# A change to a kernel

A Trainium2 kernel in raw Bass. Each change is traced through the code before it is run; then its result is given, and at the end why.

## The inputs

The reference program's inputs, by name, type and shape:

~~~text
L0_attn_x: float32 [16, 256, 128]
L0_attn_phazor_init_re: float32 [128]
L0_attn_phazor_init_im: float32 [128]
L0_attn_phazor_angle: float32 [128]
L0_attn_ln_minus_ln_phazor_abs: float32 [128]
L0_attn_last_conv_re: float32 [128]
L0_attn_last_conv_im: float32 [128]
L0_attn_ln_phazor_scale: float32 [128]
L0_ffn_router: float32 [128, 8]
L0_ffn_experts_gate: float32 [8, 128, 64]
L0_ffn_experts_up: float32 [8, 128, 64]
L0_ffn_experts_down: float32 [8, 64, 128]
L0_ffn_shared_gate: float32 [128, 128]
L0_ffn_shared_up: float32 [128, 128]
L0_ffn_shared_down: float32 [128, 128]
L1_attn_gamma: float32 [128]
L1_attn_w_q: float32 [128, 1024]
L1_attn_w_kv: float32 [128, 2048]
L1_attn_null_kv: float32 [16, 4, 64]
L1_attn_q_scale: float32 [64]
L1_attn_k_scale: float32 [64]
L1_attn_w_out: float32 [1024, 128]
L1_ffn_router_w: float32 [128, 4]
L1_ffn_router_b: float32 [4]
L1_ffn_load_balancer: float32 [4]
L1_ffn_sw_w1: float32 [128, 512]
L1_ffn_sw_w3: float32 [128, 512]
L1_ffn_sw_w2: float32 [512, 128]
L1_ffn_me_eq_w: float32 [128, 128]
L1_ffn_me_eq_b: float32 [128]
L1_ffn_me_wv: float32 [128, 128]
L1_ffn_me_bv: float32 [128]
L1_ffn_me_wo: float32 [128, 128]
L1_ffn_me_bo: float32 [128]
L1_ffn_me_c1w: float32 [128, 256]
L1_ffn_me_c1b: float32 [256]
L1_ffn_me_c2w: float32 [256, 128]
L1_ffn_me_c2b: float32 [128]
L1_ffn_ce_syn_w: float32 [128, 128]
L1_ffn_ce_syn_b: float32 [128]
L1_ffn_ce_wv: float32 [128, 128]
L1_ffn_ce_bv: float32 [128]
L1_ffn_ce_wo: float32 [128, 128]
L1_ffn_ce_bo: float32 [128]
L1_ffn_ce_n1g: float32 [128]
L1_ffn_ce_n1b: float32 [128]
L1_ffn_ce_f1w: float32 [128, 256]
L1_ffn_ce_f1b: float32 [256]
L1_ffn_ce_f2w: float32 [256, 128]
L1_ffn_ce_f2b: float32 [128]
L1_ffn_ce_n2g: float32 [128]
L1_ffn_ce_n2b: float32 [128]
L1_ffn_ce_gen_w: float32 [128, 128]
L1_ffn_ce_gen_b: float32 [128]
L1_ffn_ml_w1: float32 [128, 512]
L1_ffn_ml_b1: float32 [512]
L1_ffn_ml_w2: float32 [512, 128]
L1_ffn_ml_b2: float32 [128]
~~~

## The kernel

This version passes the check below. Parts that the changes do not touch are left out, as marked.

~~~python
from contextlib import ExitStack
import numpy as np
from concourse import mybir
F32 = mybir.dt.float32
F32R = mybir.dt.float32r
I32 = mybir.dt.int32
U32 = mybir.dt.uint32
ALU = mybir.AluOpType
ACT = mybir.ActivationFunctionType
AX_X = mybir.AxisListType.X
P = 128
EPS = 1e-5
TWO_PI = 6.283185307179586
# ... lines 14 to 23 left out
a_mix.9 l_u.3 a_scores.6 a_mix.10 l_hg.3 l_hu.3 a_oT.4 l_c.3 a_mix.11 l_g.4 a_scores.7 a_mix.12 l_hg.4 l_hc.3
a_mix.13 l_u.4 l_hu.4 a_oT.5 a_mix.14 l_down.0 a_mix.15 l_down.1 a_oT.6 a_oT.7 a_oT.8 l_dstats l_end l_down.2 l_astats l_down.3
# ... lines 26 to 35 stand in the diff
    def __init__(self, sem, per):
        self.sem, self.per = sem, per
    def at(self, g, n=None):
        return g * self.per + (self.per if n is None else n)
class Norm:
    def __init__(self, sb, signal, name, more=0, twice=False):
# ... lines 42 to 45 left out
        self.steps = signal(name + "_steps", 13 + more)
        self.rooted = signal(name + "_rooted", 1)
        self.scale, self.add = (1.0 + EPS, EPS * EPS) if twice else (1.0, EPS)
def program(nc, a, out):
    x = a["L0_attn_x"]
    B, L, D = x.shape
    SEQ = 2
    G = B // SEQ
    T = SEQ * L // P
    N = T * P
    H, DH, NULLS = 16, 64, 2
    E0 = a["L0_ffn_router"].shape[1]
    HID0 = a["L0_ffn_experts_gate"].shape[2] * E0
    J0 = HID0 // P
    I1 = a["L1_ffn_sw_w1"].shape[1]
    J1 = I1 // P
    E1 = a["L1_ffn_router_w"].shape[1]
    assert D == P and L == 2 * P and T == 4 and N == 512 and E0 == 8 and G >= 4
    start = 2.0 ** (-2.0 ** (-1.0))
    SLOPES = [start * start ** i for i in range(H)]
    MID = P // 2 - 1
    STEEP = 2
    LOW = 32
    with ExitStack() as ctx:
        def sb(name, shape, dt=F32):
            return ctx.enter_context(nc.sbuf_tensor(name, shape, dt))
        def sem(name):
            return ctx.enter_context(nc.semaphore(name))
        def signal(name, per):
            return Signal(sem(name), per)
        bank = [ctx.enter_context(nc.psum_tensor(f"bank{i}", [P, 512], F32)) for i in range(8)]
# ... lines 77 to 83 left out
        ident = sb("ident", [P, P])
        causal = sb("causal", [P, P])
# ... lines 86 to 92 stand in the diff
        conv_b = sb("conv_b", [P, L])
        conv_c = sb("conv_c", [P, L])
        decay_row = sb("decay_row", [P, N])
        vec = sb("vec", [P, 40])
        slope = sb("slope", [P, H])
        bias_k0 = sb("bias_k0", [P, H])
        bias_k0b = sb("bias_k0b", [P, STEEP])
        bias_k1 = sb("bias_k1", [P, H])
        bias_null = sb("bias_null", [P, T, H, NULLS])
        qk_scale = sb("qk_scale", [P, 1])
        w0_router = split_weight("w0_router", E0)
        w0_gate = split_weight("w0_gate", HID0 + P)
        w0_up = split_weight("w0_up", HID0 + P)
        w0_down = sb("w0_down", [P, J0 + 1, P])
        w_q = split_weight("w_q", H * DH)
        w_kv = split_weight("w_kv", 2 * H * DH)
        w_out = sb("w_out", [P, H * DH // P, P])
        w_nk = split_weight("w_nk", H * NULLS)
        w_nv = sb("w_nv", [H * NULLS, P])
        w1_router = sb("w1_router", [P, 8])
        b1_router = sb("b1_router", [P, 8])
        w_sw1 = sb("w_sw1", [P, I1])
        w_sw3 = sb("w_sw3", [P, I1])
        w_sw2 = sb("w_sw2", [P, J1, P])
        w_me = sb("w_me", [P, 2 * P])
        w_c2 = sb("w_c2", [P, 2, P])
        w_ce = sb("w_ce", [P, P])
        w_f1 = sb("w_f1", [P, 2 * P])
        w_f2 = sb("w_f2", [P, 2, P])
        w_gen = sb("w_gen", [P, P])
# ... lines 123 to 129 left out
        row_res = sb("row_res", [P, P])
        row_out = sb("row_out", [P, E1, P])
        xin = sb("xin", [P, T, D])
# ... lines 133 to 156 left out
        coef0 = sb("coef0", [LOW + E0, N], F32R)
# ... lines 158 to 164 left out
        val_flat = sb("val", [P, T * H * (DH + 1) + P - DH - 1])
        val = val_flat[:, 0:T * H * (DH + 1)].rearrange("p (t h d) -> p t h d", t=T, h=H)
# ... lines 167 to 171 left out
        mixed = sb("mixed", [P, T, H * DH])
# ... lines 173 to 198 left out
        col = {n: vec[:, i:i + 1] for i, n in enumerate(vlist)}
        c1b = vec[:, 26:28]
        f1b = vec[:, 28:30]
        nk_rows = mixed[0:32, 0, 0:64]
        nv_rows = mixed[0:32, 0, 64:128]
        qs_row = mixed[0:32, 0, 128:192]
# ... lines 205 to 207 left out
        nv_z = mixed[0:32, 0, 448:576]
        par_i = sb("par_i", [32, 2], I32)
        par = mixed[0:32, 0, 576:578]
        nk_ss = mixed[0:32, 0, 578:580]
        nk_zT = mixed[:, 0, 640:672]
        nv_zT = mixed[:, 0, 672:704]
        nv_pad = mixed[:, 1, 0:256].rearrange("p (c r) -> p c r", c=8)
        me_raw = [mixed[:, 2, 128 * i:128 * i + 128] for i in range(3)]
        me_c1 = mixed[:, 2, 384:640]
        me_p1 = mixed[:, 2, 640:896]
        me_p2 = mixed[:, 3, 0:256]
        ce_raw = [mixed[:, 3, 256 + 128 * i:384 + 128 * i] for i in range(3)]
        ce_v2 = mixed[:, 3, 640:768]
        time = kT[:, 0, 0:L + 1]
# ... lines 222 to 224 left out
        rpow = kT[:, 4, 0:L + 1]
        part_a = kT[:, 5, 0:L + 1]
        part_b = kT[:, 6, 0:L + 1]
        wT = [kT[:, 7, 128 * i:128 * i + 128] for i in range(4)] + [qT[:, 7, 128 * i:128 * i + 128] for i in range(3)]
        wqT = qT[:, 0:2, :].rearrange("p a (c n) -> p (a c) n", n=P)
        colb = [qT[:, 2, 128 * i:128 * i + 128] for i in range(3)]
        row_tmp = [qT[:, 3, 128 * i:128 * i + 128] for i in range(4)]
        lb_row = qT[:, 4, 0:8]
        w0_gate_raw = unit_flat[:, 0:HID0 + P]
        w0_up_raw = unit_flat[:, HID0 + P:2 * (HID0 + P)]
        w0_router_raw = unit_flat[:, 2 * (HID0 + P):2 * (HID0 + P) + E0]
        w_q_raw = unit_flat[:, 5 * N:5 * N + H * DH]
# ... lines 237 to 242 stand in the diff
        loaded3 = sem("loaded3")
        made = sem("made")
        pool_made = sem("pool_made")
# ... lines 246 to 254 stand in the diff
        all_set = sem("all_set")
        dve_passed = sem("dve_passed")
        pool_passed = sem("pool_passed")
        x_loaded = signal("x_loaded", 16)
        stored = signal("stored", 16)
        n_x = Norm(sb, signal, "n_x")
        n_y = Norm(sb, signal, "n_y", more=1)
# ... lines 262 to 276 left out
        def use(kind, t=0, k=0):
            return ring.index((kind, t, k))
        l_turned = signal("l_turned", 3)
        l_conv = signal("l_conv", 6)
# ... lines 281 to 283 left out
        l_pick = signal("l_pick", 10 + 2 * T)
        l_coefd = signal("l_coefd", 1)
        l_exp = signal("l_exp", 1)
        l_g = signal("l_g", J0 + 1)
        l_u = signal("l_u", J0 + 1)
        l_c = signal("l_c", J0)
        l_tanh = signal("l_tanh", J0 + 1)
        l_hg = signal("l_hg", J0 + 1)
        l_hu = signal("l_hu", J0 + 1)
        l_hc = signal("l_hc", J0)
        l_down = signal("l_down", T)
# ... lines 295 to 337 left out
        f_e = signal("f_e", T)
        f_bias = signal("f_bias", 5)
# ... lines 340 to 347 stand in the diff
            for name, *rest in S:
                if name.lower() in steps:
# ... lines 350 to 362 left out
        def first(g):
            return known(g) and g == 0
        xv = x.rearrange("(g s) (b p) d -> g p (s b) d", s=SEQ, p=P)
        ov = out.rearrange("(g s) (b p) d -> g p (s b) d", s=SEQ, p=P)
        column = lambda v: v.rearrange("(p a) -> p a", a=1)
# ... lines 368 to 431 stand in the diff
                load_x(i + 2)
                store(i - 1)
# ... lines 434 to 436 left out
            sp.wait_ge(stored.sem, stored.at(G))
        @block.gpsimd
        def _(pool):
            n = [0]
# ... lines 441 to 491 stand in the diff
                                       conv[:, 2 + k, :].rearrange("p (s t) -> p s t", s=SEQ),
                                       w[:].unsqueeze(1).to_broadcast([P, SEQ, L]), ALU.mult).then_inc(l_gain.sem, 1)
            def keep_x2(g):
                if not first(g):
                    pool.wait_ge(n_o.steps.sem, n_o.steps.at(g - 1))
                pool.wait_ge(n_d.steps.sem, n_d.steps.at(g))
                pool.sem_inc(pool_passed, 1)
# ... lines 499 to 516 left out
            def weigh_biases(g):
# ... lines 518 to 522 left out
                for e in range(1, E1):
                    if e == E1 - 1:
                        pool.wait_ge(f_bias.sem, f_bias.at(g, e))
                    pool.tensor_tensor(terms[e - 1], row_out[:, e, :].unsqueeze(1).to_broadcast([P, T, D]),
                                       pick1[:, 0, :, e:e + 1].to_broadcast([P, T, D]), ALU.mult).then_inc(f_bias.sem, 1)
                    if e > 1:
# ... lines 529 to 535 stand in the diff
                "f_bias": weigh_biases, "f_end_stats": root(n_f),
            })
        @block.scalar
        def _(act):
            n = [0]
# ... lines 541 to 558 stand in the diff
                made_by(act.activation(nv_zT, bank[0][:, 32:64], ACT.Copy))
                for i in range(2):
                    made_by(act.activation(wT[4 + i], bank[0][:, 128 * (i + 1):128 * (i + 2)], ACT.Copy))
                for k in range(2):
                    act.wait_ge(pe_made, k + 2)
                    made_by(act.activation(wqT[:, 4 * k:4 * k + 4, :], bank[1 + k][:].rearrange("p (c n) -> p c n", n=P), ACT.Copy))
                act.wait_ge(pe_made, 4)
                for i in range(3):
                    made_by(act.activation(wT[i], bank[7][:, 128 * i:128 * i + 128], ACT.Copy))
            def s_fold1():
                act.wait_ge(pe_made, 6)
                made_by(act.activation(me_p1, bank[1][:, 0:256], ACT.Copy))
            def s_fold2():
                act.wait_ge(pe_made, 7)
                made_by(act.activation(me_p2, bank[1][:, 256:512], ACT.Copy))
            def s_fold3():
# ... lines 575 to 666 left out
            def f_ce_apply(g):
                act.wait_ge(f_ce.sem, f_ce.at(g, 2))
                act.activation(ce_T, bank[6][:], ACT.Copy).then_inc(f_cec.sem, 1)
# ... lines 670 to 672 left out
            def f_ce2_apply(g):
# ... lines 674 to 679 stand in the diff
                "a_scores": score_exps, "a_ot": out_cols,
# ... lines 681 to 684 left out
        def _(dve):
            n = [0]
            def link(i):
                n[0] += 1
                i.then_inc(made, 1)
                dve.wait_ge(made, n[0])
            def split(w, full):
                link(V.tensor_copy(w.hi, full))
                link(V.tensor_tensor(w.lo, full, w.hi.bitcast(F32), ALU.subtract))
            V = nc.vector
            def s_phase():
                dve.wait_ge(act_made, 1)
                link(V.tensor_tensor(col["z"], col["decay"], col["scale"], ALU.mult))
# ... lines 698 to 704 stand in the diff
                    link(V.tensor_scalar(turns, frac, ROUND, None, ALU.add))
# ... lines 706 to 715 stand in the diff
                link(V.tensor_scalar(conv_a[:], part_a[:, 0:L], col["gate"], None, ALU.mult))
# ... lines 717 to 804 stand in the diff
                for t in range(T):
                    V.bn_stats(norm.six[:, t, :], tile(t)).then_inc(s.sem, 1)
                dve.wait_ge(s.sem, s.at(g, 4))
                dve.sem_inc(dve_passed, 1)
# ... lines 809 to 811 left out
                V.tensor_scalar(norm.var[:], norm.mv[:, :, 1], norm.scale, norm.add, ALU.mult, ALU.add).then_inc(s.sem, 1)
            def apply(norm, g, dst, tile):
                dve.wait_ge(norm.rooted.sem, norm.rooted.at(g))
                for t in range(T):
                    V.tensor_scalar(dst[:, t, :], tile(t), norm.mv[:, t, 0:1], norm.rstd[:, t:t + 1],
                                    ALU.subtract, ALU.mult).then_inc(norm.steps.sem, 1)
            def add_residual(norm, g, dst, normed, res):
# ... lines 819 to 829 stand in the diff
                                    bank[7][:].rearrange("p (s t) -> p s t", s=SEQ),
                                    w[:, 0:L].unsqueeze(1).to_broadcast([P, SEQ, L]), ALU.mult).then_inc(l_conv.sem, 1)
                for k in range(2):
                    dve.wait_ge(l_conv.sem, l_conv.at(g, 1 + k))
                    V.tensor_tensor_scan(conv[:, 2 + k, :], decay_row[:], conv[:, k, :], 0.0, ALU.mult, ALU.add).then_inc(l_conv.sem, 1)
            def e_sum(g):
# ... lines 836 to 841 left out
            def l_turn2(g):
                dve.wait_ge(l_turned.sem, l_turned.at(g, 2))
                stats(n_y, g, lambda t: bank[3][:, t * P:(t + 1) * P])
            def l_res(g):
# ... lines 846 to 1038 left out
            def f_end(g):
                apply(n_f, g, x4m, lambda t: x4m[:, t, :])
# ... lines 1041 to 1048 stand in the diff
                "a_null": a_null, "a_ss": a_sums, "a_u": a_units,
                "a_nexp": a_nexp_, "a_mix": a_mixes, "a_o": a_out_, "a_end": a_end,
# ... lines 1051 to 1055 left out
        def _(pe):
            mm = nc.tensor.matmul
            def mm3(dst, left, right):
                mm(dst, left.hi, right.hi, start=True, stop=False)
                mm(dst, left.hi, right.lo, start=False, stop=False)
                return mm(dst, left.lo, right.hi, start=False, stop=True)
            def turn(dst, src):
# ... lines 1063 to 1080 stand in the diff
            def s_fold1():
                pe.wait_ge(act_made, 14)
                mm(bank[7][:, 3 * P:], wT[5], ce_raw[2], start=True, stop=True).then_inc(pe_made, 1)
                mm(bank[1][:, 0:2 * P], wT[2], me_c1, start=True, stop=True).then_inc(pe_made, 1)
            def s_fold2():
                pe.wait_ge(act_made, 15)
                mm(bank[1][:, 2 * P:], wT[1], me_p1, start=True, stop=True).then_inc(pe_made, 1)
            def s_fold3():
                pe.wait_ge(act_made, 16)
                mm(bank[2][:, 0:2 * P], wT[0], me_p2, start=True, stop=True).then_inc(pe_made, 1)
# ... lines 1091 to 1096 stand in the diff
                mm(bank[0][:, 2 * P:3 * P], colb[2], w_gen[:], start=True, stop=True)
                for j in range(2):
# ... lines 1099 to 1109 left out
            def s_split():
                pe.wait_ge(all_set, 1)
            def e_turn1(g):
# ... lines 1113 to 1365 left out
~~~

## The check

Each version is built for the chip and then run in the instruction-level simulator with its race detector on. The run must end, and the outputs must be finite and agree with the reference within bounds. A version can fail by a data race, a semaphore race, a deadlock, NaN or inf, wrong values, a read of memory that it has not written, or a refusal by the build. The simulator fills memory that was never written with NaN and refuses most reads of bytes that still belong to an earlier tile.

## Change 1, to the kernel above

~~~diff
--- before.py
+++ after.py
@@ -26,10 +26,10 @@
 l_aapply a_o a_out l_x l_xl a_end
 """
 PROLOGUE = """
-e_stats s_phase e_apply s_conv e_turn1 e_scan s_w0 e_sum l_turn2 s_alibi l_res s_scale s_raw s_turn l_norm
-l_turn3 l_route l_pick l_exp l_coef l_cT s_fold1 l_g.0 s_pad s_fold2 l_hg.0 s_v2 l_u.0 s_fold3 l_c.0 s_fold4
-l_hu.0 l_g.1 l_g.2 l_hc.0 l_hg.1 s_bias l_u.1 l_c.1 l_hu.1 l_hc.1 E_stats l_c.2 l_hg.2 l_u.2 l_hu.2 l_hg.3 l_g.3
-l_u.3 E_apply l_hc.2 s_split l_c.3 l_hu.3 l_g.4 l_hc.3 l_hg.4 l_u.4 l_hu.4 E_turn1 E_scan l_down.0 l_down.1
+s_phase e_stats s_decay e_apply e_turn1 e_scan s_sel s_conv s_last e_sum s_w0 l_turn2 s_slopes s_fill s_alibi s_scale s_colb s_raw l_res l_norm
+l_turn3 l_route s_turn l_pick l_exp l_coef l_cT s_fold1 l_g.0 s_pad s_fold2 l_hg.0 s_v2 l_u.0 s_fold3 l_c.0 s_fold4
+l_hu.0 l_g.1 l_g.2 l_hc.0 l_hg.1 s_kvlo s_bias l_u.1 l_c.1 l_hu.1 l_hc.1 E_stats l_c.2 l_hg.2 l_u.2 l_hu.2 l_hg.3 l_g.3
+l_u.3 s_qlo E_apply l_hc.2 s_split l_c.3 l_hu.3 l_g.4 l_hc.3 l_hg.4 l_u.4 l_hu.4 E_turn1 E_scan l_down.0 l_down.1
 l_down.2 l_down.3 l_dstats l_end l_astats E_sum l_aapply l_xl l_x
 """
 class Signal:
@@ -86,7 +86,6 @@
         expert_no = sb("expert_no", [P, 4, 8])
         minus_half = sb("minus_half", [P, 16])
         sel = sb("sel", [LOW + E0, HID0], F32R)
-        part_no = sb("part_no", [P, 1])
         cos_t = sb("cos_t", [P, L + 1])
         sin_t = sb("sin_t", [P, L + 1])
         conv_a = sb("conv_a", [P, L])
@@ -237,6 +236,7 @@
         w_kv_raw = square[:].rearrange("p k n -> p (k n)")
         sel_f = qT[0:LOW + E0, 5, :]
         zraw = sb("zraw", [P, 4])
+        x0_loaded = sem("x0_loaded")
         loaded0 = sem("loaded0")
         loaded1 = sem("loaded1")
         loaded2 = sem("loaded2")
@@ -246,9 +246,18 @@
         act_made = sem("act_made")
         pe_made = sem("pe_made")
         z_made = sem("z_made")
+        conv_set = sem("conv_set")
         phase_made = sem("phase_made")
+        w0_rounded = sem("w0_rounded")
+        w0_rest = sem("w0_rest")
         w0_made = sem("w0_made")
+        alibi_made = sem("alibi_made")
+        wq_scaled = sem("wq_scaled")
+        qkv_rounded = sem("qkv_rounded")
+        f_scaled = sem("f_scaled")
+        colb_made = sem("colb_made")
         nk_summed = sem("nk_summed")
+        nk_rooted = sem("nk_rooted")
         raw_made = sem("raw_made")
         pad_made = sem("pad_made")
         v2_made = sem("v2_made")
@@ -340,8 +349,10 @@
         f_eb = signal("f_eb", E1 * T)
         def rows3(ap):
             return ap.rearrange("p (t d) -> p t d", t=T)
-        LOADS2, LOADS3 = 25, 25
-        POOL_MADE = 10 + H + 5 + 6
+        POOL_TIME, POOL_IDENT = 1, 4
+        POOL_SEL = POOL_IDENT + 7
+        POOL_SLOPE = POOL_SEL + 6 + H
+        POOL_FILLED = POOL_SLOPE + 8
         ACT_MADE = 17
         block = ctx.enter_context(nc.Block())
         def play(steps, S, **group):
@@ -368,64 +379,60 @@
         columns = lambda v: v.rearrange("(c p) -> p c", p=P)
         row = lambda v, n=P: v.partition_broadcast(n)
         nkv = a["L1_attn_null_kv"].rearrange("h (n two) d -> (h n) two d", two=2)
-        loads = [
+        loads2 = [
             (w_q_raw, a["L1_attn_w_q"]), (w_kv_raw, a["L1_attn_w_kv"]),
-            (w_out[:], a["L1_attn_w_out"].rearrange("(c p) d -> p c d", p=P)),
             (col["gamma"], column(a["L1_attn_gamma"])),
             (vec[0:64, 14:15], column(a["L1_attn_q_scale"])), (vec[64:128, 14:15], column(a["L1_attn_q_scale"])),
             (vec[0:64, 15:16], column(a["L1_attn_k_scale"])), (vec[64:128, 15:16], column(a["L1_attn_k_scale"])),
             (qs_row, row(a["L1_attn_q_scale"], 32)), (ks_row, row(a["L1_attn_k_scale"], 32)),
             (nk_rows, nkv[:, 0, :]), (nv_rows, nkv[:, 1, :]),
+            (ce_raw[0], a["L1_ffn_ce_syn_w"]), (ce_raw[1], a["L1_ffn_ce_wv"]), (ce_raw[2], a["L1_ffn_ce_wo"]),
+            (me_raw[0], a["L1_ffn_me_eq_w"]), (me_raw[1], a["L1_ffn_me_wv"]), (me_raw[2], a["L1_ffn_me_wo"]),
+            (me_c1, a["L1_ffn_me_c1w"]),
+            (col["eq_b"], column(a["L1_ffn_me_eq_b"])), (col["me_bv"], column(a["L1_ffn_me_bv"])),
+            (col["me_bo"], column(a["L1_ffn_me_bo"])),
+            (col["syn_b"], column(a["L1_ffn_ce_syn_b"])), (col["ce_bv"], column(a["L1_ffn_ce_bv"])),
+            (col["n1b"], column(a["L1_ffn_ce_n1b"])), (col["n2b"], column(a["L1_ffn_ce_n2b"])),
+            (w_f1[:], a["L1_ffn_ce_f1w"]), (w_gen[:], a["L1_ffn_ce_gen_w"]),
+            (w_out[:], a["L1_attn_w_out"].rearrange("(c p) d -> p c d", p=P)),
+        ]
+        loads3 = [
             (w1_router[:, 0:E1], a["L1_ffn_router_w"]),
             (b1_router[:, 0:E1], row(a["L1_ffn_router_b"])), (lb_row[:, 0:E1], row(a["L1_ffn_load_balancer"])),
-            (w_sw1[:], a["L1_ffn_sw_w1"]), (w_sw3[:], a["L1_ffn_sw_w3"]),
-            (w_sw2[:], a["L1_ffn_sw_w2"].rearrange("(c p) d -> p c d", p=P)),
-            (me_raw[0], a["L1_ffn_me_eq_w"]), (me_raw[1], a["L1_ffn_me_wv"]), (me_raw[2], a["L1_ffn_me_wo"]),
-            (me_c1, a["L1_ffn_me_c1w"]), (w_c2[:], a["L1_ffn_me_c2w"].rearrange("(c p) d -> p c d", p=P)),
-            (col["eq_b"], column(a["L1_ffn_me_eq_b"])), (col["me_bv"], column(a["L1_ffn_me_bv"])),
-            (col["me_bo"], column(a["L1_ffn_me_bo"])), (c1b, columns(a["L1_ffn_me_c1b"])),
-            (ce_raw[0], a["L1_ffn_ce_syn_w"]), (ce_raw[1], a["L1_ffn_ce_wv"]), (ce_raw[2], a["L1_ffn_ce_wo"]),
-            (col["syn_b"], column(a["L1_ffn_ce_syn_b"])), (col["ce_bv"], column(a["L1_ffn_ce_bv"])),
+            (c1b, columns(a["L1_ffn_me_c1b"])),
             (row_tmp[0], row(a["L1_ffn_ce_bo"])), (row_tmp[1], row(a["L1_ffn_ce_f2b"])),
             (row_tmp[2], row(a["L1_ffn_ce_gen_b"])), (row_tmp[3], row(a["L1_ffn_ce_n1b"])),
             (row_g1[:], row(a["L1_ffn_ce_n1g"])),
-            (col["n1g"], column(a["L1_ffn_ce_n1g"])), (col["n1b"], column(a["L1_ffn_ce_n1b"])),
-            (col["n2g"], column(a["L1_ffn_ce_n2g"])), (col["n2b"], column(a["L1_ffn_ce_n2b"])),
-            (w_f1[:], a["L1_ffn_ce_f1w"]), (w_f2[:], a["L1_ffn_ce_f2w"].rearrange("(c p) d -> p c d", p=P)),
-            (f1b, columns(a["L1_ffn_ce_f1b"])), (w_gen[:], a["L1_ffn_ce_gen_w"]),
+            (col["n1g"], column(a["L1_ffn_ce_n1g"])), (col["n2g"], column(a["L1_ffn_ce_n2g"])),
+            (f1b, columns(a["L1_ffn_ce_f1b"])),
+            (w_sw1[:], a["L1_ffn_sw_w1"]), (w_sw3[:], a["L1_ffn_sw_w3"]),
+            (w_sw2[:], a["L1_ffn_sw_w2"].rearrange("(c p) d -> p c d", p=P)),
+            (w_c2[:], a["L1_ffn_me_c2w"].rearrange("(c p) d -> p c d", p=P)),
+            (w_f2[:], a["L1_ffn_ce_f2w"].rearrange("(c p) d -> p c d", p=P)),
             (w_ml1[:], a["L1_ffn_ml_w1"]), (w_ml2[:], a["L1_ffn_ml_w2"].rearrange("(c p) d -> p c d", p=P)),
             (b_ml[:], columns(a["L1_ffn_ml_b1"])),
             (row_out[:, 1, :], row(a["L1_ffn_me_c2b"])), (row_out[:, 3, :], row(a["L1_ffn_ml_b2"])),
         ]
-        assert len(loads) == LOADS2 + LOADS3
+        LOADS2, LOADS3 = len(loads2), len(loads3)
         @block.sync
         def _(sp):
             def load_x(g):
-                if not first(g):
-                    sp.wait_ge(n_y.steps.sem, n_y.steps.at(g - 1))
+                sp.wait_ge(n_y.steps.sem, n_y.steps.at(g - 1))
                 sp.dma_start(xin[:], xv[g]).then_inc(x_loaded.sem, 16)
             def store(g):
                 sp.wait_ge(n_f.steps.sem, n_f.steps.at(g))
                 sp.dma_start(ov[g], x4[:]).then_inc(stored.sem, 16)
             sp.sem_inc(stored.sem, stored.per)
-            load_x(0)
-            for name, v in (("lnabs", "L0_attn_ln_minus_ln_phazor_abs"), ("angle", "L0_attn_phazor_angle"),
-                            ("scale", "L0_attn_ln_phazor_scale"), ("init_re", "L0_attn_phazor_init_re"),
+            sp.sem_inc(x_loaded.sem, x_loaded.per)
+            for name, v in (("lnabs", "L0_attn_ln_minus_ln_phazor_abs"), ("scale", "L0_attn_ln_phazor_scale"),
+                            ("angle", "L0_attn_phazor_angle"), ("init_re", "L0_attn_phazor_init_re"),
                             ("init_im", "L0_attn_phazor_init_im"), ("last_re", "L0_attn_last_conv_re"),
                             ("last_im", "L0_attn_last_conv_im")):
                 sp.dma_start(col[name], column(a[v])).then_inc(loaded0, 16)
-            for dst, src in (
-                (w0_router_raw, a["L0_ffn_router"]),
-                (w0_gate_raw[:, 0:HID0].rearrange("p (e d) -> p e d", e=E0), a["L0_ffn_experts_gate"].rearrange("e h d -> h e d")),
-                (w0_up_raw[:, 0:HID0].rearrange("p (e d) -> p e d", e=E0), a["L0_ffn_experts_up"].rearrange("e h d -> h e d")),
-                (w0_gate_raw[:, HID0:], a["L0_ffn_shared_gate"]),
-                (w0_up_raw[:, HID0:], a["L0_ffn_shared_up"]),
-                (w0_down[:, 0:J0, :], a["L0_ffn_experts_down"].rearrange("e d h -> (e d) h").rearrange("(j p) h -> p j h", p=P)),
-                (w0_down[:, J0, :], a["L0_ffn_shared_down"]),
-            ):
-                sp.dma_start(dst, src).then_inc(loaded1, 16)
-            for dst, src in loads[0::2]:
+            for dst, src in loads2:
                 sp.dma_start(dst, src, allow_slow_non_contiguous=True).then_inc(loaded2, 16)
+            for dst, src in loads3:
+                sp.dma_start(dst, src, allow_slow_non_contiguous=True).then_inc(loaded3, 16)
             load_x(1)
             load_x(2)
             for i in range(1, G - 2):
@@ -441,51 +448,65 @@
             def made_by(i):
                 n[0] += 1
                 i.then_inc(pool_made, 1)
+            made_by(pool.iota(time, pattern=[[1, L + 1]], base=0, channel_multiplier=0, allow_small_or_imprecise_dtypes=True))
             made_by(pool.memset(ident[:], 0.0))
-            made_by(pool.memset(causal[:], 1.0))
-            made_by(pool.memset(sel_f, 0.0))
-            pool.wait_ge(pool_made, n[0])
-            for r in range(2):
-                made_by(pool.memset(sel_f[LOW * r:LOW * r + E0, :], 1.0))
-                pool.wait_ge(pool_made, n[0])
-            made_by(pool.iota(time, pattern=[[1, L + 1]], base=0, channel_multiplier=0, allow_small_or_imprecise_dtypes=True))
-            made_by(pool.iota(expert_no[:].rearrange("p t e -> p (t e)"), pattern=[[0, T], [1, 8]], base=0, channel_multiplier=0, allow_small_or_imprecise_dtypes=True))
-            made_by(pool.iota(part_no[:], pattern=[[0, 1]], base=0, channel_multiplier=1, allow_small_or_imprecise_dtypes=True))
-            made_by(pool.iota(par_i[:], pattern=[[0, 2]], base=0, channel_multiplier=1))
             made_by(pool.memset(minus_half[:], -0.5))
-            for h in range(H):
-                made_by(pool.memset(slope[:, h:h + 1], SLOPES[h]))
-            made_by(pool.memset(val_flat[:], 1.0))
-            made_by(pool.memset(nv_pad, 0.0))
-            made_by(pool.memset(w1_router[:, E1:8], 0.0))
-            made_by(pool.memset(b1_router[:, E1:8], -1e30))
-            made_by(pool.memset(row_out[:, 0, :], 0.0))
             pool.wait_ge(pool_made, n[0])
             made_by(pool.affine_select(out=ident[:], in_=ident[:], compare_op=ALU.not_equal, fill=1.0, base=0,
                                        pattern=[[-1, P]], channel_multiplier=1))
-            made_by(pool.affine_select(out=causal[:], in_=causal[:], compare_op=ALU.is_ge, fill=0.0, base=0,
-                                       pattern=[[1, P]], channel_multiplier=-1))
-            for r in range(2):
-                sel_r = sel_f[LOW * r:LOW * r + E0, :]
-                made_by(pool.affine_select(out=sel_r, in_=sel_r, compare_op=ALU.is_ge, fill=0.0, base=0,
-                                           pattern=[[1, HID0]], channel_multiplier=-(HID0 // E0)))
+            assert n[0] == POOL_IDENT
+            def s_sel():
+                made_by(pool.memset(sel_f, 0.0))
+                for r in range(2):
+                    pool.wait_ge(pool_made, n[0])
+                    made_by(pool.memset(sel_f[LOW * r:LOW * r + E0, :], 1.0))
+                for r in range(2):
+                    sel_r = sel_f[LOW * r:LOW * r + E0, :]
+                    pool.wait_ge(pool_made, n[0])
+                    made_by(pool.affine_select(out=sel_r, in_=sel_r, compare_op=ALU.is_ge, fill=0.0, base=0,
+                                               pattern=[[1, HID0]], channel_multiplier=-(HID0 // E0)))
+                for r in range(2):
+                    sel_r = sel_f[LOW * r:LOW * r + E0, :]
+                    pool.wait_ge(pool_made, n[0])
+                    made_by(pool.affine_select(out=sel_r, in_=sel_r, compare_op=ALU.is_ge, fill=0.0, base=HID0 // E0 - 1,
+                                               pattern=[[-1, HID0]], channel_multiplier=HID0 // E0))
+                assert n[0] == POOL_SEL
+            def s_slopes():
+                made_by(pool.iota(expert_no[:].rearrange("p t e -> p (t e)"), pattern=[[0, T], [1, 8]], base=0, channel_multiplier=0, allow_small_or_imprecise_dtypes=True))
+                made_by(pool.iota(par_i[:], pattern=[[0, 2]], base=0, channel_multiplier=1))
+                for i, start in enumerate((-MID, -(MID + P), -(P - 1), 1)):
+                    made_by(pool.iota(zraw[:, i:i + 1], pattern=[[0, 1]], base=start, channel_multiplier=1, allow_small_or_imprecise_dtypes=True))
+                for h in range(H):
+                    made_by(pool.memset(slope[:, h:h + 1], SLOPES[h]))
+                assert n[0] == POOL_SLOPE
+            def s_fill():
+                made_by(pool.memset(causal[:], 1.0))
+                made_by(pool.memset(val[:, :, :, DH:DH + 1], 1.0))
+                made_by(pool.memset(val_flat[:, T * H * (DH + 1):], 1.0))
+                made_by(pool.memset(nv_pad, 0.0))
+                made_by(pool.memset(w1_router[:, E1:8], 0.0))
+                made_by(pool.memset(b1_router[:, E1:8], -1e30))
+                made_by(pool.memset(row_out[:, 0, :], 0.0))
                 pool.wait_ge(pool_made, n[0])
-            pool.wait_ge(pool_made, n[0])
-            for r in range(2):
-                sel_r = sel_f[LOW * r:LOW * r + E0, :]
-                made_by(pool.affine_select(out=sel_r, in_=sel_r, compare_op=ALU.is_ge, fill=0.0, base=HID0 // E0 - 1,
-                                           pattern=[[-1, HID0]], channel_multiplier=HID0 // E0))
+                made_by(pool.affine_select(out=causal[:], in_=causal[:], compare_op=ALU.is_ge, fill=0.0, base=0,
+                                           pattern=[[1, P]], channel_multiplier=-1))
+                assert n[0] == POOL_FILLED
                 pool.wait_ge(pool_made, n[0])
-            assert n[0] == POOL_MADE
+            def s_colb():
+                pool.wait_ge(loaded2, 16 * LOADS2)
+                for i, name in enumerate(("syn_b", "ce_bv", "n2b")):
+                    pool.tensor_copy(colb[i], col[name].to_broadcast([P, P])).then_inc(colb_made, 1)
             def null_norms():
                 pool.wait_ge(nk_summed, 1)
-                pool.tensor_tensor(nk_ss[:, 1:2], nk_ss[:, 0:1], minus_half[0:32, 0:1], ALU.pow).then_inc(pool_made, 1)
+                pool.tensor_tensor(nk_ss[:, 1:2], nk_ss[:, 0:1], minus_half[0:32, 0:1], ALU.pow).then_inc(nk_rooted, 1)
             def root(norm):
                 def step(g):
                     pool.wait_ge(norm.steps.sem, norm.steps.at(g, 9))
                     pool.tensor_tensor(norm.rstd[:], norm.var[:], minus_half[:, 0:4], ALU.pow).then_inc(norm.rooted.sem, 1)
                 return step
             def conv_gains(g):
+                if first(g):
+                    pool.wait_ge(conv_set, 1)
                 for k, w in enumerate((conv_a, conv_b)):
                     pool.wait_ge(l_conv.sem, l_conv.at(g, 3 + k))
                     pool.tensor_tensor(conv[:, k, :].rearrange("p (s t) -> p s t", s=SEQ),
@@ -529,7 +550,7 @@
                         pool.wait_ge(f_bias.sem, f_bias.at(g, 2 * e - 2))
                         pool.tensor_tensor(mix_bias, mix_bias, terms[e - 1], ALU.add).then_inc(f_bias.sem, 1)
             plan(pool, {
-                "s_scale": null_norms,
+                "s_sel": s_sel, "s_slopes": s_slopes, "s_fill": s_fill, "s_colb": s_colb, "s_scale": null_norms,
                 "e_stats": root(n_x), "e_scan": conv_gains, "l_turn2": root(n_y), "l_res": root(n_l), "l_dstats": root(n_d),
                 "l_astats": root(n_a), "a_keep": keep_x2, "a_ss": norms, "a_scores": mask, "a_o": root(n_o),
                 "f_stats": root(n_m), "f_ce": root(n_c), "f_ce_apply": ce_residual2, "f_ce2": root(n_c2),
@@ -541,18 +562,65 @@
             def made_by(i):
                 n[0] += 1
                 i.then_inc(act_made, 1)
-            act.wait_ge(loaded0, 16 * 7)
-            made_by(act.activation(col["decay"], col["lnabs"], ACT.Exp))
-            act.wait_ge(z_made, 1)
-            made_by(act.activation(col["r"], col["nz"], ACT.Exp))
-            act.wait_ge(pool_made, POOL_MADE)
-            made_by(act.activation(rpow, time, ACT.Exp, scale=col["nz"]))
-            assert n[0] == 3
-            act.wait_ge(phase_made, 1)
-            made_by(act.activation(sin_t[:], part_a, ACT.Sin, scale=TWO_PI))
-            made_by(act.activation(cos_t[:], part_b, ACT.Sin, scale=TWO_PI))
-            for dst, src in loads[1::2]:
-                act.dma_start(dst, src, allow_slow_non_contiguous=True).then_inc(loaded3, 16)
+            act.dma_start(xin[:], xv[0]).then_inc(x0_loaded, 16)
+            for dst, src in (
+                (w0_router_raw, a["L0_ffn_router"]),
+                (w0_gate_raw[:, 0:HID0].rearrange("p (e d) -> p e d", e=E0), a["L0_ffn_experts_gate"].rearrange("e h d -> h e d")),
+                (w0_gate_raw[:, HID0:], a["L0_ffn_shared_gate"]),
+                (w0_up_raw[:, 0:HID0].rearrange("p (e d) -> p e d", e=E0), a["L0_ffn_experts_up"].rearrange("e h d -> h e d")),
+                (w0_up_raw[:, HID0:], a["L0_ffn_shared_up"]),
+                (w0_down[:, 0:J0, :], a["L0_ffn_experts_down"].rearrange("e d h -> (e d) h").rearrange("(j p) h -> p j h", p=P)),
+                (w0_down[:, J0, :], a["L0_ffn_shared_down"]),
+            ):
+                act.dma_start(dst, src).then_inc(loaded1, 16)
+            def s_phase():
+                act.wait_ge(loaded0, 16 * 7)
+                made_by(act.activation(col["decay"], col["lnabs"], ACT.Exp))
+                act.wait_ge(z_made, 1)
+                made_by(act.activation(col["r"], col["nz"], ACT.Exp))
+                act.wait_ge(pool_made, POOL_TIME)
+                made_by(act.activation(rpow, time, ACT.Exp, scale=col["nz"]))
+                act.wait_ge(phase_made, 1)
+                made_by(act.activation(sin_t[:], part_a, ACT.Sin, scale=TWO_PI))
+                act.wait_ge(phase_made, 2)
+                made_by(act.activation(cos_t[:], part_b, ACT.Sin, scale=TWO_PI))
+                assert n[0] == 5
+            def s_w0():
+                act.wait_ge(loaded1, 16 * 7)
+                for w, full in ((w0_router, w0_router_raw), (w0_gate, w0_gate_raw), (w0_up, w0_up_raw)):
+                    act.activation(w.hi, full, ACT.Copy).then_inc(w0_rounded, 1)
+                act.activation(w0_down[:], w0_down[:], ACT.Copy, scale=0.5).then_inc(w0_rest, 1)
+                act.wait_ge(pool_made, POOL_SEL)
+                act.activation(sel[:], sel_f, ACT.Copy).then_inc(w0_rest, 1)
+                act.activation(coef0[:], sel_f, ACT.Copy, scale=0.0).then_inc(w0_rest, 1)
+            def s_alibi():
+                act.wait_ge(pool_made, POOL_SLOPE)
+                for dst, hs, i in ((bias_k0[:, 0:STEEP], slice(0, STEEP), 0), (bias_k0b[:], slice(0, STEEP), 1),
+                                   (bias_k1[:, 0:STEEP], slice(0, STEEP), 0), (bias_k0[:, STEEP:H], slice(STEEP, H), 2),
+                                   (bias_k1[:, STEEP:H], slice(STEEP, H), 3)):
+                    act.activation(dst, slope[:, hs], ACT.Copy, scale=zraw[:, i:i + 1]).then_inc(alibi_made, 1)
+                for k in range(NULLS):
+                    for b in range(2):
+                        act.activation(bias_null[:, b::2, 0:STEEP, k], slope[:, 0:STEEP].unsqueeze(1).to_broadcast([P, T // 2, STEEP]), ACT.Copy,
+                                       scale=float(k - NULLS - MID - P * b)).then_inc(alibi_made, 1)
+                    act.activation(bias_null[:, :, STEEP:H, k], slope[:, STEEP:H].unsqueeze(1).to_broadcast([P, T, H - STEEP]), ACT.Copy,
+                                   scale=float(k - NULLS - (P - 1))).then_inc(alibi_made, 1)
+            def s_scale():
+                act.wait_ge(loaded2, 16 * LOADS2)
+                act.activation(w_q_raw, w_q_raw, ACT.Copy, scale=col["gamma"]).then_inc(wq_scaled, 1)
+                act.activation(w_kv.hi, w_kv_raw, ACT.Copy, scale=col["gamma"]).then_inc(qkv_rounded, 1)
+                act.wait_ge(wq_scaled, 1)
+                act.activation(w_q.hi, w_q_raw, ACT.Copy).then_inc(qkv_rounded, 1)
+            def s_bias():
+                act.wait_ge(loaded3, 16 * LOADS3)
+                act.activation(w_sw2[:], w_sw2[:], ACT.Copy, scale=0.5).then_inc(f_scaled, 1)
+                act.wait_ge(pe_made, 9)
+                act.activation(w_ce[:], bank[0][:, 0:P], ACT.Copy).then_inc(f_scaled, 1)
+                act.activation(w_f1[:], w_f1[:], ACT.Copy, scale=col["n1g"]).then_inc(f_scaled, 1)
+                act.activation(w_gen[:], w_gen[:], ACT.Copy, scale=col["n2g"]).then_inc(f_scaled, 1)
+                act.wait_ge(pool_made, POOL_FILLED)
+                act.wait_ge(alibi_made, 11)
+                act.wait_ge(w0_rest, 3)
             def s_turn():
                 act.wait_ge(pe_made, 1)
                 made_by(act.activation(nk_zT, bank[0][:, 0:32], ACT.Copy))
@@ -674,6 +742,7 @@
                 act.wait_ge(f_gT.sem, f_gT.at(g))
                 act.activation(ce_T, bank[6][:], ACT.Copy).then_inc(f_cec.sem, 1)
             plan(act, {
+                "s_phase": s_phase, "s_w0": s_w0, "s_alibi": s_alibi, "s_scale": s_scale, "s_bias": s_bias,
                 "s_turn": s_turn, "s_fold1": s_fold1, "s_fold2": s_fold2, "s_fold3": s_fold3,
                 "l_turn3": to_cols, "l_exp": exps0, "l_ct": coef_cols, "l_g": tanh_l,
                 "l_x": xa_cols, "a_m": projected, "a_t": flat, "a_v": values, "a_nexp": null_exps,
@@ -698,7 +767,7 @@
                 link(V.tensor_scalar(col["nz"], col["z"], -1.0, None, ALU.mult))
                 dve.sem_inc(z_made, 1)
                 link(V.tensor_tensor(col["theta"], col["angle"], col["scale"], ALU.mult))
-                dve.wait_ge(pool_made, POOL_MADE)
+                dve.wait_ge(pool_made, POOL_TIME)
                 link(V.tensor_scalar(phase, time, col["theta"], 1.0 / TWO_PI, ALU.mult, ALU.mult))
                 for shift, dst in ((0.0, part_a), (0.25, part_b)):
                     link(V.tensor_scalar(frac, phase, shift, None, ALU.add))
@@ -706,10 +775,16 @@
                     link(V.tensor_scalar(turns, turns, -ROUND, None, ALU.add))
                     link(V.tensor_tensor(frac, frac, turns, ALU.subtract))
                     link(V.tensor_scalar(dst, frac, 0.4999999, -0.4999999, ALU.min, ALU.max))
-                dve.sem_inc(phase_made, 1)
+                    dve.sem_inc(phase_made, 1)
+            def s_decay():
+                dve.wait_ge(act_made, 2)
+                dve.wait_ge(pool_made, POOL_TIME)
+                dr = decay_row[:].rearrange("p (s t) -> p s t", s=SEQ)
+                link(V.tensor_scalar(dr, time[:, 0:L].unsqueeze(1).to_broadcast([P, SEQ, L]), 0.0, col["r"], ALU.mult, ALU.add))
+                link(V.memset(dr[:, :, 0:1], 0.0))
+                link(V.tensor_scalar(col["gate"], col["r"], -1.0, 1.0, ALU.mult, ALU.add))
             def s_conv():
                 dve.wait_ge(act_made, 5)
-                link(V.tensor_scalar(col["gate"], col["r"], -1.0, 1.0, ALU.mult, ALU.add))
                 c0, s0 = cos_t[:, 0:L], sin_t[:, 0:L]
                 link(V.tensor_scalar(part_a[:, 0:L], s0, col["init_im"], None, ALU.mult))
                 link(V.scalar_tensor_tensor(out=part_a[:, 0:L], in0=c0, scalar=col["init_re"], in1=part_a[:, 0:L], op0=ALU.mult, op1=ALU.subtract))
@@ -717,88 +792,71 @@
                 link(V.tensor_scalar(part_b[:, 0:L], c0, col["init_im"], None, ALU.mult))
                 link(V.scalar_tensor_tensor(out=part_b[:, 0:L], in0=s0, scalar=col["init_re"], in1=part_b[:, 0:L], op0=ALU.mult, op1=ALU.add))
                 link(V.tensor_scalar(conv_b[:], part_b[:, 0:L], col["gate"], None, ALU.mult))
+                dve.sem_inc(conv_set, 1)
+            def s_last():
                 c1, s1 = cos_t[:, 1:L + 1], sin_t[:, 1:L + 1]
                 link(V.tensor_scalar(part_a[:, 0:L], s1, col["last_im"], None, ALU.mult))
                 link(V.scalar_tensor_tensor(out=part_a[:, 0:L], in0=c1, scalar=col["last_re"], in1=part_a[:, 0:L], op0=ALU.mult, op1=ALU.subtract))
                 link(V.tensor_tensor(part_a[:, 0:L], part_a[:, 0:L], rpow[:, 1:L + 1], ALU.mult))
                 link(V.tensor_scalar(conv_c[:], part_a[:, 0:L], col["gate"], None, ALU.mult))
-                dr = decay_row[:].rearrange("p (s t) -> p s t", s=SEQ)
-                link(V.tensor_scalar(dr, time[:, 0:L].unsqueeze(1).to_broadcast([P, SEQ, L]), 0.0, col["r"], ALU.mult, ALU.add))
-                link(V.memset(dr[:, :, 0:1], 0.0))
-            def s_alibi():
-                link(V.tensor_scalar(zraw[:, 0:1], part_no[:], -float(MID), None, ALU.add))
-                link(V.tensor_scalar(zraw[:, 1:2], part_no[:], -float(MID + P), None, ALU.add))
-                link(V.tensor_scalar(zraw[:, 2:3], part_no[:], -float(P - 1), None, ALU.add))
-                link(V.tensor_scalar(zraw[:, 3:4], part_no[:], 1.0, None, ALU.add))
-                link(V.tensor_scalar(bias_k0[:, 0:STEEP], slope[:, 0:STEEP], zraw[:, 0:1], None, ALU.mult))
-                link(V.tensor_scalar(bias_k0b[:], slope[:, 0:STEEP], zraw[:, 1:2], None, ALU.mult))
-                link(V.tensor_scalar(bias_k1[:, 0:STEEP], slope[:, 0:STEEP], zraw[:, 0:1], None, ALU.mult))
-                link(V.tensor_scalar(bias_k0[:, STEEP:H], slope[:, STEEP:H], zraw[:, 2:3], None, ALU.mult))
-                link(V.tensor_scalar(bias_k1[:, STEEP:H], slope[:, STEEP:H], zraw[:, 3:4], None, ALU.mult))
-                for t in range(T):
-                    for k in range(NULLS):
-                        link(V.tensor_scalar(bias_null[:, t, 0:STEEP, k], slope[:, 0:STEEP], float(k - NULLS - MID - P * (t % 2)), None, ALU.mult))
-                        link(V.tensor_scalar(bias_null[:, t, STEEP:H, k], slope[:, STEEP:H], float(k - NULLS - (P - 1)), None, ALU.mult))
             def s_w0():
-                dve.wait_ge(loaded1, 16 * 7)
-                link(V.tensor_scalar(w0_down[:], w0_down[:], 0.5, None, ALU.mult))
-                for w, full in ((w0_router, w0_router_raw), (w0_gate, w0_gate_raw), (w0_up, w0_up_raw)):
-                    split(w, full)
-                link(V.tensor_copy(sel[:], sel_f))
-                link(V.tensor_scalar(coef0[:], sel_f, 0.0, None, ALU.mult))
+                for k, (w, full) in enumerate(((w0_router, w0_router_raw), (w0_gate, w0_gate_raw), (w0_up, w0_up_raw))):
+                    dve.wait_ge(w0_rounded, k + 1)
+                    link(V.tensor_tensor(w.lo, full, w.hi.bitcast(F32), ALU.subtract))
+                dve.wait_ge(w0_rest, 3)
                 dve.sem_inc(w0_made, 1)
             def s_scale():
                 dve.wait_ge(loaded2, 16 * LOADS2)
-                dve.wait_ge(loaded3, 16 * LOADS3)
-                link(V.tensor_scalar(w_sw2[:], w_sw2[:], 0.5, None, ALU.mult))
-                link(V.tensor_scalar(w_q_raw, w_q_raw, col["gamma"], None, ALU.mult))
-                link(V.tensor_scalar(w_kv_raw, w_kv_raw, col["gamma"], None, ALU.mult))
                 link(V.tensor_tensor(qk_scale[:], col["qs"], col["ks"], ALU.mult))
-                link(V.tensor_tensor(b1_router[:, 0:E1], b1_router[:, 0:E1], lb_row[:, 0:E1], ALU.add))
                 link(V.tensor_tensor(qs_row, qs_row, ks_row, ALU.mult))
                 link(V.tensor_tensor(nk_sq, nk_rows, nk_rows, ALU.mult))
                 link(V.tensor_reduce(nk_ss[:, 0:1], nk_sq, AX_X, ALU.add))
                 link(V.tensor_scalar(nk_ss[:, 0:1], nk_ss[:, 0:1], 1e-24, None, ALU.max))
                 dve.sem_inc(nk_summed, 1)
             def s_raw():
+                dve.wait_ge(pool_made, POOL_SLOPE)
                 link(V.tensor_scalar(par_i[:], par_i[:], 1, 1, ALU.logical_shift_right, ALU.bitwise_and))
                 link(V.tensor_copy(par[:, 1:2], par_i[:, 0:1]))
                 link(V.tensor_scalar(par[:, 0:1], par[:, 1:2], -1.0, 1.0, ALU.mult, ALU.add))
-                dve.wait_ge(pool_made, POOL_MADE + 1)
-                link(V.tensor_scalar(nk_rows, nk_rows, nk_ss[:, 1:2], None, ALU.mult))
-                link(V.tensor_tensor(nk_rows, nk_rows, qs_row, ALU.mult))
+                for s in range(2):
+                    link(V.tensor_scalar(nv_z[:, 64 * s:64 * s + 64], nv_rows, par[:, s:s + 1], None, ALU.mult))
+                dve.wait_ge(nk_rooted, 1)
+                link(V.scalar_tensor_tensor(out=nk_rows, in0=nk_rows, scalar=nk_ss[:, 1:2], in1=qs_row, op0=ALU.mult, op1=ALU.mult))
                 for s in range(2):
                     link(V.tensor_scalar(nk_z[:, 64 * s:64 * s + 64], nk_rows, par[:, s:s + 1], None, ALU.mult))
-                    link(V.tensor_scalar(nv_z[:, 64 * s:64 * s + 64], nv_rows, par[:, s:s + 1], None, ALU.mult))
-                link(V.tensor_copy(colb[0], col["syn_b"].to_broadcast([P, P])))
-                link(V.tensor_copy(colb[1], col["ce_bv"].to_broadcast([P, P])))
-                link(V.tensor_copy(colb[2], col["n2b"].to_broadcast([P, P])))
                 dve.sem_inc(raw_made, 1)
             def s_pad():
                 dve.wait_ge(act_made, 7)
-                for c in range(8):
-                    link(V.tensor_copy(nv_pad[:, c, 4 * c:4 * c + 4], nv_zT[:, 4 * c:4 * c + 4]))
+                dve.wait_ge(pool_made, POOL_FILLED)
+                link(V.tensor_copy(mixed[:, 1, 0:288].rearrange("p (c r) -> p c r", c=8)[:, :, 0:4],
+                                   nv_zT.rearrange("p (c r) -> p c r", c=8)))
                 dve.sem_inc(pad_made, 1)
             def s_v2():
                 dve.wait_ge(pe_made, 5)
                 link(V.tensor_tensor(ce_v2, bank[7][:, 384:512], ident[:], ALU.add))
                 dve.sem_inc(v2_made, 1)
             def s_bias():
+                dve.wait_ge(loaded3, 16 * LOADS3)
+                dve.wait_ge(pool_made, POOL_FILLED)
+                link(V.tensor_tensor(b1_router[:, 0:E1], b1_router[:, 0:E1], lb_row[:, 0:E1], ALU.add))
+                link(V.tensor_tensor(row_res[:], row_tmp[1], row_tmp[3], ALU.add))
                 dve.wait_ge(pe_made, 9)
-                link(V.tensor_copy(w_ce[:], bank[0][:, 0:P]))
                 link(V.tensor_tensor(row_ce[:], bank[0][:, P:2 * P], row_tmp[0], ALU.add))
                 link(V.tensor_tensor(row_out[:, 2, :], bank[0][:, 2 * P:3 * P], row_tmp[2], ALU.add))
-                link(V.tensor_tensor(row_res[:], row_tmp[1], row_tmp[3], ALU.add))
                 link(V.tensor_tensor(b_me[:], bank[7][:, 0:2], c1b, ALU.add))
                 link(V.tensor_tensor(b_f1[:], bank[7][:, 2:4], f1b, ALU.add))
                 split(w_nk, bank[7][:, 8:8 + H * NULLS])
                 link(V.tensor_copy(w_nv[:], bank[7][0:H * NULLS, 128:128 + P]))
-                link(V.tensor_scalar(w_f1[:], w_f1[:], col["n1g"], None, ALU.mult))
-                link(V.tensor_scalar(w_gen[:], w_gen[:], col["n2g"], None, ALU.mult))
+            def s_kvlo():
+                dve.wait_ge(qkv_rounded, 1)
+                link(V.scalar_tensor_tensor(out=w_kv.lo, in0=w_kv_raw, scalar=col["gamma"], in1=w_kv.hi.bitcast(F32), op0=ALU.mult, op1=ALU.subtract))
+            def s_qlo():
+                dve.wait_ge(qkv_rounded, 2)
+                link(V.tensor_tensor(w_q.lo, w_q_raw, w_q.hi.bitcast(F32), ALU.subtract))
             def s_split():
                 dve.wait_ge(act_made, ACT_MADE)
-                for w, full in ((w_q, w_q_raw), (w_kv, w_kv_raw)):
-                    split(w, full)
+                dve.wait_ge(f_scaled, 4)
+                dve.wait_ge(alibi_made, 11)
                 dve.sem_inc(all_set, 1)
             def stats(norm, g, tile):
                 s = norm.steps
@@ -819,11 +877,16 @@
                 dve.wait_ge(norm.steps.sem, norm.steps.at(g, 13))
                 V.tensor_tensor(dst[:], normed[:], res[:], ALU.add).then_inc(norm.steps.sem, 1)
             def e_stats(g):
-                dve.wait_ge(x_loaded.sem, x_loaded.at(g))
+                if first(g):
+                    dve.wait_ge(x0_loaded, 16)
+                else:
+                    dve.wait_ge(x_loaded.sem, x_loaded.at(g))
                 stats(n_x, g, lambda t: xin[:, t, :])
             def e_apply(g):
                 apply(n_x, g, xn, lambda t: xin[:, t, :])
             def e_scan(g):
+                if first(g):
+                    dve.wait_ge(act_made, 5)
                 dve.wait_ge(l_turned.sem, l_turned.at(g, 1))
                 for k, w in enumerate((cos_t, sin_t)):
                     V.tensor_tensor(conv[:, k, :].rearrange("p (s t) -> p s t", s=SEQ),
@@ -1041,8 +1104,8 @@
                 dve.wait_ge(stored.sem, stored.at(g))
                 add_residual(n_f, g, x4, x4m, x3)
             plan(dve, {
-                "s_phase": s_phase, "s_conv": s_conv, "s_alibi": s_alibi, "s_w0": s_w0, "s_scale": s_scale, "s_raw": s_raw,
-                "s_pad": s_pad, "s_v2": s_v2, "s_bias": s_bias, "s_split": s_split,
+                "s_phase": s_phase, "s_decay": s_decay, "s_conv": s_conv, "s_last": s_last, "s_w0": s_w0, "s_scale": s_scale, "s_raw": s_raw,
+                "s_pad": s_pad, "s_kvlo": s_kvlo, "s_qlo": s_qlo, "s_v2": s_v2, "s_bias": s_bias, "s_split": s_split,
                 "e_stats": e_stats, "e_apply": e_apply, "e_scan": e_scan, "e_sum": e_sum, "l_turn2": l_turn2, "l_res": l_res,
                 "l_norm": l_norm, "l_turn3": l_turn3, "l_ct": l_cT, "l_xl": l_xl, "l_route": l_route, "l_pick": l_pick_, "l_coef": l_coef, "l_hg": l_hg_, "l_hu": l_hu_,
                 "l_hc": l_hc_, "l_dstats": l_down_, "l_end": l_end, "l_astats": a_stats, "l_aapply": a_apply,
@@ -1063,18 +1126,22 @@
                 for t in range(4):
                     last = nc.tensor.transpose(dst[:, t * P:(t + 1) * P], src(t), ident[:])
                 return last
-            pe.wait_ge(pool_made, POOL_MADE)
+            pe.wait_ge(pool_made, POOL_IDENT)
             def s_w0():
                 pe.wait_ge(w0_made, 1)
+                pe.wait_ge(w0_rest, 3)
             def s_turn():
                 pe.wait_ge(raw_made, 1)
+                pe.wait_ge(loaded2, 16 * LOADS2)
                 nc.tensor.transpose(bank[0][:, 0:32], nk_z, ident[0:32, 0:32])
                 nc.tensor.transpose(bank[0][:, 32:64], nv_z, ident[0:32, 0:32])
                 for i in range(2):
                     last = nc.tensor.transpose(bank[0][:, (i + 1) * P:(i + 2) * P], ce_raw[i], ident[:])
                 last.then_inc(pe_made, 1)
+                pe.wait_ge(wq_scaled, 1)
                 for k in range(2):
                     turn(bank[1 + k], lambda t: w_q_raw[:, (4 * k + t) * P:(4 * k + t + 1) * P]).then_inc(pe_made, 1)
+                pe.wait_ge(l_conv.sem, l_conv.at(0, 2))
                 for i in range(3):
                     last = nc.tensor.transpose(bank[7][:, i * P:(i + 1) * P], me_raw[i], ident[:])
                 last.then_inc(pe_made, 1)
@@ -1091,6 +1158,7 @@
             def s_fold4():
                 pe.wait_ge(v2_made, 1)
                 pe.wait_ge(pad_made, 1)
+                pe.wait_ge(colb_made, 3)
                 mm(bank[0][:, 0:P], wT[4], ce_v2, start=True, stop=True)
                 mm(bank[0][:, P:2 * P], colb[0], ce_v2, start=True, stop=False)
                 mm(bank[0][:, P:2 * P], colb[1], ce_raw[2], start=False, stop=True)
~~~

### Trace

1. The hunks in the diff's order.
 - `PROLOGUE` is reordered, with new steps s_decay, s_sel, s_last, s_slopes, s_fill, s_colb, s_kvlo and s_qlo. s_turn moves behind l_route.
 - `part_no` goes. Ten semaphores come, among them x0_loaded, conv_set, w0_rounded and w0_rest.
 - Pool constants are now POOL_TIME, POOL_IDENT, POOL_SEL, POOL_SLOPE and POOL_FILLED.
 - Loads split into loads2 and loads3, all on sync. x group 0 and the w0 loads go to the scalar queue.
 - Pool setup is cut into steps. `val_flat` is only partly filled and `zraw` comes from iota.
 - ACT takes the hi roundings, alibi biases, w_sw2, w_ce, w_f1, w_gen, sel and coef0.
 - DVE gets split s_phase/s_decay/s_conv/s_last, shorter s_w0/s_scale/s_bias and a one-copy s_pad.
 - PE waits POOL_IDENT, w0_rest, loaded2, wq_scaled, l_conv and colb_made.

2. Pool counts. Top level: iota time 1, ident memset 2, minus_half 3, affine 4 = POOL_IDENT. s_sel: 1+2+2+2 = 7, giving 11. s_slopes: 2+4+16 = 22 = 6+H, giving 33. s_fill: seven memsets and one affine = 8, giving 41. The asserts agree. Can `wait_ge(pool_made, 1)` be met by an increment other than iota's? Only Pool increments it, and the Trainium skill calls that queue strict FIFO. iota is the first instruction, so 1 means iota.

3. Group 0 of x. `act.dma_start(xin[:], xv[0]).then_inc(x0_loaded, 16)` and `dve.wait_ge(x0_loaded, 16)` pair. For g=1, at(1) = 32: `sp.sem_inc(x_loaded.sem, 16)` plus one DMA. load_x(1) waits n_y.steps.at(0), so xin is not overwritten early. G-1 DMAs and the bump give 16·G. Closed.

4. Loads. loads2: 2+1+4+2+2+3+3+1+3+2+2+2+1 = 28. loads3: 3+1+4+1+2+1+2+1+1+1+2+1+2 = 22. Sum 50, as before. Each reader needs its set. DVE s_scale, ACT s_scale and Pool s_colb wait all of loads2. PE s_turn waits loads2, which holds ce_raw, me_raw, me_c1, w_out, w_f1 and w_gen. DVE s_bias waits loads3 for lb_row, row_tmp, c1b, f1b. ACT s_bias waits it for w_sw2, n1g, n2g. w_c2, w_f2 and the ml weights are behind all_set, after DVE s_bias.

5. Phase chain. ACT: decay 1, r 2, rpow 3, sin 4, cos 5. DVE raises phase_made once per part, after `link` has waited for the write of part_a, then part_b. s_decay waits act_made 2 and POOL_TIME: r and time exist. s_conv overwrites part_a only after act_made 5. e_scan at group 0 waits act_made 5, so cos_t and sin_t exist; decay_row was linked in s_decay.

6. Does Pool's `wait_ge(conv_set, 1)` close a cycle? e_scan needs l_turned 1 (PE after POOL_IDENT) and act_made 5 (ACT needs only loaded0, POOL_TIME and DVE). Neither needs conv_gains. s_conv needs only act_made 5. Pool then proceeds to s_sel, ACT s_w0 gets POOL_SEL, and DVE s_w0 gets w0_rest 3. e_sum comes after s_last, so conv_c is written.

7. Further along: Pool l_turn2 waits n_y from DVE l_turn2, which follows DVE s_w0, already served. Pool s_slopes and s_fill follow freely, then null_norms waits nk_summed from DVE s_scale. DVE s_raw waits POOL_SLOPE (passed) and nk_rooted. ACT s_alibi needs POOL_SLOPE. ACT s_turn and PE s_turn both sit after l_route, in the same place. PE there needs raw_made, wq_scaled and l_conv 2, all from earlier steps. No cycle appears.

8. ACT counts. s_turn: 6, 7 for nk_zT and nv_zT, 8, 9 for wT[4], wT[5], 10, 11, then 12–14; folds 15–17. PE waits 14, 15, 16; s_pad waits 7. pe_made: 1, 2, 3, 4, then 5, 6, 7, 8, 9. s_bias waits 9. All agree.

9. w0 and q/kv splits. ACT writes w.hi, w0_rounded k+1, and DVE subtracts. alibi_made: 5 + 2·(2+1) = 11. w0_rest: w0_down, sel, coef0 = 3. w_kv.hi rounds raw·gamma; w_kv.lo computes raw·gamma − hi. w_q_raw is scaled in place, wq_scaled 1, then hi is read; s_qlo waits qkv_rounded 2. Values match the old ones.

10. Alibi values: zraw = p−63, p−191, p−127, p+1, as before. bias_null `b::2` uses P·b for t%2 = b. ACT's scale operands are [P,1] or immediates, which the Trainium skill's ScalarE page allows. ACT reads `bias_k0`, `bias_k0b` and `bias_k1` after its own `wait_ge(alibi_made, 11)`, and DVE reads `bias_null` after its own.

11. s_pad: view 0:288 with c=8 has row 36, so column block c lands at 36c..36c+3. The old place was 32c+4c = 36c. The last ends at 256, inside nv_pad. POOL_FILLED orders the zero fill.

12. `val_flat` no longer gets 1.0 in the first DH columns. Can a 128-wide window at h=15 read head 0 of t+1 before it is written? The tail of 63 columns suggests such windows. The lines of a_v, a_mix and most of the schedule are left out, so the order cannot be checked here. The ones column and tail are written, ordered by s_pad's POOL_FILLED wait before all_set. This stays a small risk.

13. expert_no is read from l_coef on, after DVE's POOL_SLOPE wait.

14. PSUM. ACT reads `bank[0][:, 0:P]` for w_ce while DVE reads `bank[0][:, P:2 * P]`; both wait only pe_made 9. Nothing orders these. The Trainium skill's PSUM page says ScalarE and VectorE reads of one bank × quadrant collide on the chip, disjoint columns included. They are read against read at disjoint bytes, so neither changes what the other sees in a memory-order sense. A detector of write conflicts passes them; one that models the bank port would report them. This is the weakest place of the change.

15. Is ACT's read of bank 0 over before PE reuses the bank? f_scaled 4 is awaited in DVE s_split, then all_set, then PE s_split. The bank use of l_u.1 to l_hc.2 between them is left out. The banks of l_turn3 and l_route against s_turn's 0, 1, 2 and 7 are likewise left out. For bank 7, PE's `wait_ge(l_conv.sem, l_conv.at(0, 2))` covers e_scan's reads.

16. Weighing. Counts, aliases and cross-engine order close on printed lines. What remains possible is the bank 0 read pair (B), then unseen bank use, then val windows. The riskiest new data access, the shared w_kv rounding, is closed by `dve.wait_ge(qkv_rounded, 1)`. The forecast is that it passes, with a bank conflict as the main alternative.

Verdict before the run: it passes the check (chance of passing: 66 in 100).

### Result

The version failed with a data race.

~~~text
PsumBankConflict: PSUM bank conflict (core 0): DVE READ(bank0) and the earlier Activation READ(bank0) both use PSUM bank 0, partitions 0-31, and nothing orders them: the earlier instruction is Activation instruction #53 and engine DVE is only synchronized with Activation instructions through #50.
Prior Instruction I-1145 : ACT Activation wait:S[pe_made]>=9 out=[dt.float32@w_ce_set:[[128, 128], [1, 128]]] in=[dt.float32@bank0_set:[[512, 128], [1, 128]], 0, 1, 0] func=ActivationFunctionType.Copy  update:S[f_scaled]++1
Current Instruction I-3522 : DVE TensorTensor wait:S[pe_made]>=9 out=[dt.float32@row_ce_set:[[128, 128], [1, 128]]] in=[dt.float32@bank0_set+128:[[512, 128], [1, 128]], dt.float32@qT_set+1536:[[4096, 128], [1, 128]]] op=AluOpType.add  update:S[made]++1
~~~

## Trying a fix

Step 14 found it: Activation #53, the `w_ce` copy of `bank[0][:, 0:P]`, and DVE's `row_ce` read of `bank0_set+128` both wait only pe_made 9, while DVE knows Activation through #50. DVE must wait for `f_scaled` 2 (w_sw2, then w_ce); this also covers `row_out[:, 2, :]` and keeps the copy on ACT.

~~~diff
--- before.py
+++ after.py
@@ -842,4 +842,5 @@
                 link(V.tensor_tensor(row_res[:], row_tmp[1], row_tmp[3], ALU.add))
                 dve.wait_ge(pe_made, 9)
+                dve.wait_ge(f_scaled, 2)
                 link(V.tensor_tensor(row_ce[:], bank[0][:, P:2 * P], row_tmp[0], ALU.add))
                 link(V.tensor_tensor(row_out[:, 2, :], bank[0][:, 2 * P:3 * P], row_tmp[2], ALU.add))
~~~

ACT alone raises `f_scaled`, in queue order, so 2 means the `w_ce` read is over before DVE touches bank 0. The increments 3 and 4 follow the counted ones and are safe. ACT reaches `w_ce` after loads3 and pe_made 9, neither of which needs DVE's `s_bias`, so no cycle should arise. What remains is a fault hidden behind this one: left-out bank uses, or the partly filled `val_flat`. Passing is the likelier end. Chance of passing: 79 in 100.

The patched version passed the check.

The run confirms that `dve.wait_ge(f_scaled, 2)` ended the conflict and that nothing hidden behind it failed the check; the patched version was not run on a chip. It cures the fault and keeps the copy on ACT. It gives up the overlap of the two bank 0 reads, and holds back the bank 7 reads for `b_me`, `b_f1`, `w_nk` and `w_nv` too, which could stand before the wait. Moving the `w_ce` copy back to DVE would also order the reads, but would take back that part of the change.

## Why change 1 failed

The rule is that two engines' accesses to one PSUM bank × quadrant need an order between them, reads and disjoint columns included; it is in the message and in the PSUM page that step 14 names. Before the change, `link(V.tensor_copy(w_ce[:], bank[0][:, 0:P]))` stood on DVE, so one queue made all these reads.

A run on a chip can go wrong: that page measured such overlapping reads as `PSUM_COLLISION` with mostly wrong data. Whether these overlap in time was not run.

The trace in hindsight. Step 14 found the fault: it quoted both bank 0 reads, said "Nothing orders these" and recalled that such reads collide. Its reasoning that they are "read against read at disjoint bytes" does not excuse them, since colliding readers mostly get wrong data, and it left open which kind of detector the check has. The check as printed names a race detector and does not limit it to writes, and the PSUM page asks for guarding by bank × quadrant, not by address.

Step 16 went wrong. Its sentence "Counts, aliases and cross-engine order close on printed lines" is false, because step 14 had shown a pair on two engines with no order. It then ranked this certain lack of ordering as an alternative to passing; it should have led to a forecast of failure.

The counts recheck: 28 and 22 loads, Pool 4, 11, 33, 41, `alibi_made` 11, `f_scaled` 4. The doubt of step 12 about `val_flat` applies to the patched version too, since the repair leaves those memsets alone, and the simulator raised nothing there.

To carry over. When an instruction that reads or writes a PSUM bank moves to another engine, list every access that other engines make to that bank × quadrant and find what orders each pair, reads against reads and disjoint columns included; a shared wait on the producer orders neither reader after the other.
